# A change to a kernel

A Trainium2 kernel in raw Bass. Each change is traced through the code before it is run; then its result is given, and at the end why.

## The inputs

From the reference program:

~~~python
kernel_name = 'mk_metaformer_d1_conv_nchw128_r2_7d71d3'
_drawn_inputs = setup_inputs
def setup_inputs(seed: int=0):
    np.random.seed(seed)
    _w = jnp.asarray
    def _rec_inputs():
        import jax
        import jax.numpy as jnp
        _gk = jax.random.key(seed)
        x = 7.22e-05 + 1 * jax.random.normal(jax.random.fold_in(_gk, 1), (16, 64, 32, 32), jnp.float32)
        return x
    x = _rec_inputs()
    def _L0_conv_setup():
        import jax, jax.numpy as jnp
        import numpy as np
        from jax import lax
        def _conv2d_nchw(x, w, pad_h):
            return lax.conv_general_dilated(x, w, window_strides=(1, 1), padding=((pad_h, pad_h), (0, 0)), dimension_numbers=('NCHW', 'OIHW', 'NCHW'))
        key = jax.random.key(seed)
        ks = jax.random.split(key, 7)
        B, C, S, W = (16, 64, 32, 32)
        NH = 64
        return {'image': jax.random.normal(ks[0], (B, C, S, W), dtype=jnp.float32), 'w_itos': jax.random.normal(ks[1], (4 * NH, C, 3, 1), dtype=jnp.float32) * 0.05, 'b_itos': jax.random.normal(ks[2], (4 * NH,), dtype=jnp.float32) * 0.05, 'w_stos': jax.random.normal(ks[3], (4 * NH, NH, 3, 1), dtype=jnp.float32) * 0.05, 'b_stos': jax.random.normal(ks[4], (4 * NH,), dtype=jnp.float32) * 0.05, 'h0': jax.random.normal(ks[5], (NH, W, 1), dtype=jnp.float32), 'c0': jax.random.normal(ks[6], (NH, W, 1), dtype=jnp.float32)}
    _L0_conv_all = _L0_conv_setup()
    _L0_conv_in = {k: v for k, v in _L0_conv_all.items() if k in ('w_itos', 'b_itos', 'w_stos', 'b_stos', 'h0', 'c0')}
    del _L0_conv_all
    def _L0_ffn_setup():
        import jax, jax.numpy as jnp
        import numpy as np
        B, S, D, E, H, O, K = (256, 1024, 64, 32, 256, 64, 8)
        key = jax.random.key(seed)
        k0, k1, k2, k3 = jax.random.split(key, 4)
        x = jax.random.normal(k0, (B, S, D), dtype=jnp.float32)
        gate_w = jax.random.normal(k1, (E, D), dtype=jnp.float32) * (1.0 / np.sqrt(D))
        gate_b = jnp.zeros((E,), dtype=jnp.float32)
        weight1 = jax.random.uniform(k2, (E, D + 1, H), dtype=jnp.float32, minval=-1.0, maxval=1.0) * (1.0 / np.sqrt(D + 1))
        weight2 = jax.random.uniform(k3, (E, H + 1, O), dtype=jnp.float32, minval=-1.0, maxval=1.0) * (1.0 / np.sqrt(H + 1))
        return {'x': x, 'gate_w': gate_w, 'gate_b': gate_b, 'weight1': weight1, 'weight2': weight2}
    _L0_ffn_all = _L0_ffn_setup()
    _L0_ffn_in = {k: v for k, v in _L0_ffn_all.items() if k in ('gate_w', 'gate_b', 'weight1', 'weight2')}
    del _L0_ffn_all
    return {'x': x, 'L0_conv_w_itos': _L0_conv_in['w_itos'], 'L0_conv_b_itos': _L0_conv_in['b_itos'], 'L0_conv_w_stos': _L0_conv_in['w_stos'], 'L0_conv_b_stos': _L0_conv_in['b_stos'], 'L0_conv_h0': _L0_conv_in['h0'], 'L0_conv_c0': _L0_conv_in['c0'], 'L0_ffn_gate_w': _L0_ffn_in['gate_w'], 'L0_ffn_gate_b': _L0_ffn_in['gate_b'], 'L0_ffn_weight1': _L0_ffn_in['weight1'], 'L0_ffn_weight2': _L0_ffn_in['weight2']}
def setup_inputs(seed=0):
    import zlib
    import numpy as np
    out = dict(_drawn_inputs(seed))
    spreads = {'L0_ffn_gate_b': (0.0, 0.1)}
    factors = {'L0_conv_b_stos': 3.137,
     'L0_ffn_gate_w': 8.0,
     'L0_ffn_weight1': 8.0,
     'L0_ffn_weight2': 8.0}
    for name, (base, spread) in spreads.items():
        noise = np.random.default_rng([zlib.crc32(name.encode()), seed]).standard_normal(out[name].shape)
        drawn = base * np.exp(spread * noise) if base else spread * noise
        out[name] = jnp.asarray(drawn.astype(out[name].dtype))
    for name, factor in factors.items():
        out[name] = (out[name] * factor).astype(out[name].dtype)
    return out
~~~

## The kernel

This version passes the check below. Parts that the changes do not touch are left out, as marked.

~~~python
from contextlib import ExitStack
import concourse.bass as bass
from concourse import mybir
F32 = mybir.dt.float32
F16 = mybir.dt.float16
ACT = mybir.ActivationFunctionType
ALU = mybir.AluOpType
AX = mybir.AxisListType
B, C, S, W = 16, 64, 32, 32
E, K, H = 32, 8, 256
NB = B // 2
COLS = NB * W
RT = 4
TOK = RT * W
NT = S // RT
NG = NB // 2
QUAD = 4
GATES = 4 * C
GATE_ORDER = (3, 2, 0, 1)
PAD = W + 2
W_STACKS = ((0, 0, 0), (0, 1, 1), (1, 0, 0), (1, 1, 1), (1, 2, 2), (0, 0, 1), (1, 0, 1))
X_PARTS, H_PARTS, X_PAIR, H_PAIR = (0, 1), (2, 3, 4), 5, 6
EPS_CONV, EPS_FFN = 1e-6, 1e-5
DMA = 16
BN = 6
X_LOADS = ((0, 1), (1, 2), (2, 4), (4, 8))
AHEAD = 3
class Tile:
    def __init__(self, n, half, par):
        self.n, self.half, self.par = n, half, par
    def shift(self, d):
        p = self.par + d
        return Tile(self.n + d, self.half + p // 2, p % 2)
def known(v):
    return isinstance(v, int)
def wait(eng, sem, value):
    if not known(value) or value > 0:
        eng.wait_ge(sem, value)
def metaformer(nc, x, w_itos, b_itos, w_stos, b_stos, h0, c0, gate_w, gate_b, w1, w2, out, scratch0, scratch1):
    ctx = ExitStack()
    with ctx:
        def sb(name, shape, dt=F32):
            return ctx.enter_context(nc.sbuf_tensor(name, shape, dt))
        def sem(name):
            return ctx.enter_context(nc.semaphore(name))
        ident = sb("ident", [128, 128])
# ... lines 47 to 59 left out
        w2s = sb("w2s", [128, 2, E, C])
        b2_rows = sb("b2_rows", [E, C])
        b2 = sb("b2", [C, E])
# ... lines 63 to 80 left out
        h32 = sb("h32", [128, 2, COLS])
        cell = sb("cell", [128, 2, COLS])
        fc = sb("fc", [128, COLS])
        ig = sb("ig", [128, COLS])
        x1t = sb("x1t", [128, 2, NB, TOK])
        xtok = sb("xtok", [128, NT, B, C])
        st1 = sb("st1", [128, B, BN])
        v1 = sb("v1", [128, 4, B])
        r1 = sb("r1", [128, B])
        r1t = sb("r1t", [B, TOK])
        rfs = sb("rfs", [128, NT, B])
        rbf = sb("rbf", [128, NG, TOK])
        lgr = sb("lgr", [128, NG, TOK])
        lg = sb("lg", [128, NG, NT, TOK])
        top = sb("top", [128, NG, K])
        top_e = sb("top_e", [128, NG, K])
# ... lines 97 to 99 left out
        rsum = sb("rsum", [128, NG])
        pooled = sg_o[:, :].rearrange("p (g c) -> p g c", c=C)
        pmean = sb("pmean", [128, NG])
        mask = sb("mask", [128, 2])
        rmask = sb("rmask", [128, NG, 2])
        tail_room = x_stks[:, :, :, :, :].rearrange("p a b c k -> p (a b c k)").bitcast(F32)
        unpicked = [tail_room[:, NT * TOK * p:NT * TOK * p + NT * TOK] for p in range(2)]
        y = tail_room[:, 2 * NT * TOK:].rearrange("p (a k) -> p a k", a=2)
        hid = xtok[:, 0:2, :, :].rearrange("p a b c -> p (a b c)").rearrange("p (q h) -> p q h", h=H)
        hid_t = rb_xr[:, :, :].rearrange("p a (q k j) -> p (a q) k j", k=2, j=128)
        pool_t = w_stack[0:C + 1, :, :, :].rearrange("p a n k -> p (a n k)")[:, 0:2 * B * E] \
            .rearrange("p (e i) -> p e i", e=E)
        o_t = h32[0:C, :, :].rearrange("p a (i e) -> p (a i) e", e=E)
        o_blk = cell[:, :, :].rearrange("p a (g h c) -> p (a g) h c", h=2, c=C)
        pick_t = x1t[:, :, :, :]
        psum = [ctx.enter_context(nc.psum_tensor(f"ps{i}", [128, 512], F32)) for i in range(8)]
        ps_of, ps_ig = psum[0:2], psum[2:4]
        ps_t = psum[4:6]
        ps_lg, ps_r = psum[6], psum[7]
        PICK_BANKS = psum[4:6] + psum[0:2]
        HID_BANKS = psum[0:2] + psum[4:6]
        HT_BANKS = psum[2:4] + psum[6:8]
        Y_BANKS = psum
        s_const = sem("s_const")
        s_const2 = sem("s_const2")
        s_wld = sem("s_wld")
        s_wld2 = sem("s_wld2")
        s_mask = sem("s_mask")
# ... lines 128 to 131 left out
        s_lgr = sem("s_lgr")
        s_rsum = sem("s_rsum")
# ... lines 134 to 169 left out
        s_x1f = sem("s_x1f")
        s_ft = sem("s_ft")
        s_xtok = sem("s_xtok")
        s_bn1 = sem("s_bn1")
        s_fin1 = sem("s_fin1")
        s_r1 = sem("s_r1")
        s_rfs = sem("s_rfs")
        s_r1t = sem("s_r1t")
        s_r1c = sem("s_r1c")
        s_scr1 = sem("s_scr1")
        s_rbf = sem("s_rbf")
        s_lg = sem("s_lg")
        s_lgm = sem("s_lgm")
        s_top = sem("s_top")
        s_sub = sem("s_sub")
        s_exp = sem("s_exp")
        s_tope = sem("s_tope")
        s_unp = sem("s_unp")
        s_pick = sem("s_pick")
        s_pt = sem("s_pt")
        s_ptm = sem("s_ptm")
        s_pool = sem("s_pool")
# ... lines 192 to 197 left out
        s_hte = sem("s_hte")
        s_o = sem("s_o")
        s_oe = sem("s_oe")
        s_ot = sem("s_ot")
        s_ob = sem("s_ob")
        s_y = sem("s_y")
        s_ye = sem("s_ye")
        s_out = [sem(f"s_out{p}") for p in range(2)]
        x_cm = x.rearrange("(a b) c s w -> a c b (s w)", a=2)
        out_cm = out.rearrange("(a b) c s w -> a c b (s w)", a=2)
        NSTK = 6
        def half(h):
            return slice(C * h, C * h + C)
        def hi_rows(h):
            return slice(C * h, C * h + C)
        def lo_rows(h):
            return slice(C * (1 - h), C * (1 - h) + C)
        block = ctx.enter_context(nc.Block())
        @block.sync
        def _(q):
            def load_x_in(t):
                q.wait_ge(s_p0t, 2 * t.n)
                for h in range(2):
                    q.dma_start(x_in[half(h), :, :], x_cm[h, :, :, bass.ds(t.n * TOK, TOK)]).then_inc(s_xin, DMA)
            def store_r0(t):
                q.wait_ge(s_r0c, t.n)
                q.dma_start(scratch0[t.par], r0t[:, t.par, :]).then_inc(s_scr0, DMA)
            def spread_r0(t):
                q.wait_ge(s_scr0, DMA * t.n)
                for h in range(2):
                    q.dma_start(rb[half(h), :, :], scratch0[t.par].rearrange("(b h) t -> h b t", h=2)[h]
                                .partition_broadcast(C)).then_inc(s_rb, DMA)
            def stack_x(t):
                for h in range(2):
                    q.wait_ge(s_xhi, 2 * t.n + h + 1)
                    hi = x_parts[t.par][h][hi_rows(h), :, :]
                    pair, below = x_pair[t.par][h], x_pair[1 - t.par][h]
                    q.dma_start(pair[0:C, 1:RT, :], hi[:, 0:RT - 1, :]).then_inc(s_stk, DMA)
                    q.dma_start(pair[C:2 * C, :, :], hi).then_inc(s_stk, DMA)
                    q.dma_start(below[0:C, 0:1, :], hi[:, RT - 1:RT, :]).then_inc(s_stk, DMA)
            def spread_r1(t):
                q.wait_ge(s_r1c, t.n + 1)
                q.dma_start(scratch1[:, :], r1t[:, :]).then_inc(s_scr1, DMA)
                q.wait_ge(s_scr1, DMA * (t.n + 1))
                r_g = scratch1.rearrange("(g q) t -> q g t", q=QUAD)
                for k in range(QUAD):
                    q.dma_start(rbf[E * k:E * k + E, :, :], r_g[k].partition_broadcast(E)).then_inc(s_rbf, DMA)
            def keep_x1(t):
                q.wait_ge(s_x1, RT * (t.n + 1))
                q.dma_start(xc[:, :, bass.ds(t.n, 1), :], x1t[:, t.par, :, :].unsqueeze(2)).then_inc(s_x1f, DMA)
            def phase(t, first=False, left=AHEAD):
                if not first and left >= AHEAD:
                    load_x_in(t.shift(AHEAD))
                if not first:
                    keep_x1(t.shift(-1))
                if left > 0:
                    stack_x(t.shift(1))
                if left > 1:
                    store_r0(t.shift(2))
                    spread_r0(t.shift(2))
                if not first:
                    spread_r1(t.shift(-1))
            t0, t7 = Tile(0, 0, 0), Tile(NT - 1, (NT - 1) // 2, 1)
            def load_x(k):
                a, b = X_LOADS[k]
                for h in range(2):
                    q.dma_start(xc[half(h), :, a:b, :], x_cm[h, :, :, a * TOK:b * TOK]
                                .rearrange("c b (n t) -> c b n t", t=TOK)).then_inc(s_x[k], DMA)
# ... lines 266 to 295 left out
            for left in (2, 1, 0):
                phase(t7.shift(-left), left=left)
            keep_x1(t7)
            spread_r1(t7)
            q.dma_start(w1s[:, :, :], w1.rearrange("e k h -> k e h")).then_inc(s_w12, DMA)
            for k in range(2):
                q.dma_start(w2s[:, k, :, :], w2[:, 128 * k:128 * k + 128, :].rearrange("e k o -> k e o")) \
                    .then_inc(s_w12, DMA)
            for b in range(NB):
                q.wait_ge(s_ye, 2 * b + 2)
                for h in range(2):
                    q.dma_start(out_cm[h, :, b, :], y[half(h), b % 2, :]).then_inc(s_out[b % 2], DMA)
            for p in range(2):
                q.wait_ge(s_out[p], DMA * NB)
        @block.gpsimd
        def _(p):
            p.memset(gw_rows[:, :], 0.0).then_inc(s_zero, 1)
            p.memset(ident[:, :], 0.0).then_inc(s_const, 1)
            p.wait_ge(s_const, 1)
            p.affine_select(out=ident[:, :], in_=ident[:, :], compare_op=ALU.not_equal, fill=1.0,
# ... lines 316 to 325 left out
            def rsqrt0(t):
                p.wait_ge(s_fin0, 5 * (t.n + 1))
                if known(t.n) and t.n == 2:
                    p.wait_ge(s_xs, 2)
                elif not known(t.n) or t.n > 2:
                    p.wait_ge(s_r0t, t.n - 2)
                p.tensor_tensor(r0[:, t.par, :], v0[:, t.par, 1, :], pow_exp[:, :], ALU.pow).then_inc(s_r0, 1)
            def rsqrt1(t):
                p.wait_ge(s_fin1, 5 * (t.n + 1))
                p.tensor_tensor(r1[:, :], v1[:, 1, :], pow_exp[:, :], ALU.pow).then_inc(s_r1, 1)
            def residual(t, i):
                n = RT * t.n + i
                p.wait_ge(s_h32, n + 1)
                rows = slice(W * i, W * i + W)
                p.tensor_tensor(x1t[:, t.par, :, rows].unsqueeze(2), xc[:, :, bass.ds(t.n, 1), rows],
                                h32[:, i % 2, :].rearrange("p (b w) -> p b w", w=W).unsqueeze(2), ALU.add) \
                    .then_inc(s_x1, 1)
            def scale_logits(t):
                p.wait_ge(s_lgr, t.n + 1)
                p.wait_ge(s_rbf, QUAD * DMA * (t.n + 1))
                p.tensor_tensor(lg[:, :, bass.ds(t.n, 1), :], lgr[:, :, :].unsqueeze(2), rbf[:, :, :].unsqueeze(2),
                                ALU.mult).then_inc(s_lgm, 1)
# ... lines 348 to 355 left out
            def lo_of_x(t):
                p.wait_ge(s_xhi, 2 * t.n + 1)
                p.tensor_tensor(x_parts[t.par][0][lo_rows(0), :, :],
                                xr[half(0), :, :, :].rearrange("p s b w -> p s (b w)"),
                                x_parts[t.par][0][hi_rows(0), :, :], ALU.subtract).then_inc(s_xlo[0], 1)
            def phase(t, first=False, left=AHEAD):
                residual(t, 0)
                if left > 0:
                    scale_rows(t.shift(1), t.n)
                residual(t, 1)
                if not first:
                    rsqrt1(t.shift(-1))
                if left > 0:
                    if first:
                        p.wait_ge(s_x1, 2)
                    else:
                        p.wait_ge(s_r1, t.n)
                    lo_of_x(t.shift(1))
                    p.wait_ge(s_xlo[0], t.n + 2)
                residual(t, 2)
                residual(t, 3)
                if left >= AHEAD:
                    rsqrt0(t.shift(AHEAD))
                if not first:
                    p.wait_ge(s_x1f, DMA * t.n)
                    scale_logits(t.shift(-1))
            t0, t7 = Tile(0, 0, 0), Tile(NT - 1, (NT - 1) // 2, 1)
# ... lines 383 to 396 left out
            for left in (2, 1, 0):
                phase(t7.shift(-left), left=left)
            rsqrt1(t7)
            scale_logits(t7)
        @block.scalar
        def _(a):
            def hi_of_x0():
                for h in range(2):
                    for k in range(2):
                        a.wait_ge(s_xst, k + 1)
                        ins = a.activation(x_parts[0][h][hi_rows(h), :, 4 * W * k:4 * W * k + 4 * W]
                                           .rearrange("p s (b w) -> p s b w", w=W),
                                           ps_t[k][half(h), :].rearrange("p (b s w) -> p s b w", s=RT, w=W), ACT.Copy)
                    ins.then_inc(s_xhi, 1)
            def hi_of_x(t):
                a.wait_ge(s_conv, RT * t.n - 3)
                for h in range(2):
                    a.wait_ge(s_xr, t.n)
                    a.activation(x_parts[t.par][h][hi_rows(h), :, :],
                                 xr[half(h), :, :, :].rearrange("p s b w -> p s (b w)"), ACT.Copy).then_inc(s_xhi, 1)
            def hi_part(n, slot, par):
                for h in range(2):
                    a.activation(h_stk[par][h][hi_rows(h), :, 1:W + 1],
                                 h32[half(h), slot, :].rearrange("p (b w) -> p b w", w=W), ACT.Copy) \
                        .then_inc(s_hhi, 1)
# ... lines 422 to 437 left out
            def keep_tokens(t):
                for k in range(2):
                    a.wait_ge(s_ft, 2 * t.n + k + 1)
                    a.activation(xtok[:, bass.ds(t.n, 1), 8 * k:8 * k + 8, :].rearrange("p t b c -> p t (b c)"),
                                 ps_t[k][:, :].unsqueeze(1), ACT.Copy).then_inc(s_xtok, 1)
            def keep_logits(t):
                a.wait_ge(s_lg, t.n + 1)
                a.activation(lgr[:, :, :].rearrange("p g t -> p (g t)"), ps_lg[:, :], ACT.Copy).then_inc(s_lgr, 1)
            def phase(t, first=False, left=AHEAD):
                step(t, 0, between=None if first else t.shift(-1))
                step(t, 1)
                if left > 0:
                    hi_of_x(t.shift(1))
                step(t, 2)
                if not first:
                    keep_logits(t.shift(-1))
                step(t, 3)
# ... lines 455 to 471 left out
            keep_tokens(t7)
            a.wait_ge(s_lgm, NT - 1)
            keep_logits(t7)
            for g in range(NG):
                a.wait_ge(s_sub, 2 * g + 2)
                tokens = lg[:, g, :, :].rearrange("p t k -> p (t k)")
                a.activation(tokens, tokens, ACT.Exp, bias=gb_sub[:, g:g + 1], accum_out=esum[:, g:g + 1]) \
                    .then_inc(s_exp, 1)
                a.activation(top_e[:, g, :], top[:, g, :], ACT.Exp, bias=gb_sub[:, g:g + 1]).then_inc(s_exp, 1)
            a.wait_ge(s_po, 1)
            a.wait_ge(s_const2, 2)
            a.activation(pool_t[0:C, :, 0:B], psum[3][0:C, :].rearrange("p (i e) -> p e i", e=E), ACT.Copy) \
                .then_inc(s_pot, 1)
            for k in range(4):
                a.wait_ge(s_hid, k + 1)
                a.activation(hid[:, 2 * k:2 * k + 2, :].rearrange("p q h -> p (q h)"), HID_BANKS[k][:, :], ACT.Gelu) \
                    .then_inc(s_gelu, 1)
        @block.vector
        def _(v):
            def variances(t, st, var, s_bn, count, s_fin, eps):
                v.wait_ge(s_bn, count)
                v.tensor_tensor(var[:, 0, :], st[:, :, 1], st[:, :, 4], ALU.subtract).then_inc(s_fin, 1)
                v.tensor_scalar(var[:, 1, :], st[:, :, 2], 1.0 / C, eps, ALU.mult, ALU.add).then_inc(s_fin, 1)
                v.wait_ge(s_fin, 5 * t.n + 2)
                v.scalar_tensor_tensor(var[:, 2, :], var[:, 0, :], 0.25, var[:, 0, :], ALU.mult, ALU.mult) \
                    .then_inc(s_fin, 1)
                v.scalar_tensor_tensor(var[:, 3, :], st[:, :, 5], 1.0 / C, var[:, 1, :], ALU.mult, ALU.add) \
                    .then_inc(s_fin, 1)
                v.wait_ge(s_fin, 5 * t.n + 4)
                v.tensor_tensor(var[:, 1, :], var[:, 2, :], var[:, 3, :], ALU.add).then_inc(s_fin, 1)
            def stats0(t, banks):
                for k in range(2):
                    if k == 0 and (not known(t.n) or t.n > 1):
                        v.wait_ge(s_r0, t.n - 1)
                    v.wait_ge(s_p0t, 2 * t.n + k + 1)
                    for b in range(8):
                        ins = v.bn_stats(st0[:, t.par, 8 * k + b, :], banks[k][:, C * b:C * b + C])
                    ins.then_inc(s_bn0, 1)
            def variances0(t):
                variances(t, st0[:, t.par, :, :], v0[:, t.par, :, :], s_bn0, 2 * t.n + 2, s_fin0, EPS_CONV)
            def scale_tokens0():
                v.wait_ge(s_r0, 1)
                for k in range(2):
                    v.tensor_tensor(xtok[:, 0, 8 * k:8 * k + 8, :], ps_t[k][:, :].rearrange("p (b c) -> p b c", c=C),
                                    r0[:, 0, 8 * k:8 * k + 8].unsqueeze(2).to_broadcast([128, 8, C]), ALU.mult) \
                        .then_inc(s_xs, 1)
            def keep_r0t(t):
                v.wait_ge(s_r0t, t.n)
                if not known(t.n) or t.n > 2:
                    v.wait_ge(s_scr0, DMA * (t.n - 2))
                v.tensor_copy(r0t[:, t.par, :], ps_r[0:B, 0:TOK]).then_inc(s_r0c, 1)
# ... lines 523 to 532 left out
            def lo_of_x(t):
                v.wait_ge(s_xhi, 2 * t.n + 2)
                v.tensor_tensor(x_parts[t.par][1][lo_rows(1), :, :],
                                xr[half(1), :, :, :].rearrange("p s b w -> p s (b w)"),
                                x_parts[t.par][1][hi_rows(1), :, :], ALU.subtract).then_inc(s_xlo[1], 1)
# ... lines 538 to 561 left out
            def stats1(t):
                v.wait_ge(s_xtok, 2 * t.n + 2)
                for b in range(B):
                    ins = v.bn_stats(st1[:, b, :], xtok[:, bass.ds(t.n, 1), b, :].rearrange("p t c -> p (t c)"))
                ins.then_inc(s_bn1, 1)
                variances(t, st1, v1, s_bn1, t.n + 1, s_fin1, EPS_FFN)
            def keep_r1(t):
                v.wait_ge(s_r1, t.n + 1)
                v.tensor_copy(rfs[:, bass.ds(t.n, 1), :], r1[:, :].unsqueeze(1)).then_inc(s_rfs, 1)
                v.wait_ge(s_r1t, t.n + 1)
                v.tensor_copy(r1t[:, :], ps_r[0:B, 0:TOK]).then_inc(s_r1c, 1)
            def phase(t, first=False, left=AHEAD):
                ahead = t.shift(AHEAD)
                for i in range(RT):
                    step(t, i)
                    if i == 1 and left > 1:
                        keep_r0t(t.shift(2))
                    if i == 0 and not first:
                        stats1(t.shift(-1))
                    if i == 1 and left >= AHEAD:
                        stats0(ahead, ps_t)
                    if i == 2 and not first:
                        keep_r1(t.shift(-1))
                    if i == 2 and left > 0:
                        lo_of_x(t.shift(1))
                    if i == 3 and left >= AHEAD:
                        variances0(ahead)
            t0, t7 = Tile(0, 0, 0), Tile(NT - 1, (NT - 1) // 2, 1)
            for k in range(QUAD):
                for h in range(2):
                    v.memset(mask[E * k:E * k + E, h:h + 1], float(k % 2 == h)).then_inc(s_mask, 1)
            for t, banks in ((t0, ps_t), (t0.shift(1), psum[6:8])):
                stats0(t, banks)
                variances0(t)
            scale_tokens0()
            v.wait_ge(s_wld, 4 * DMA)
            for m in range(2):
                v.tensor_reduce(w_mean[:, m, :], w_rows[:, m, 0, :].rearrange("p (c k) -> p k c", k=3)[:, 0:2, :],
                                AX.X, ALU.add).then_inc(s_wstep, 1)
            v.wait_ge(s_wstep, 2)
            v.tensor_scalar(w_mean[:, :, :], w_mean[:, :, :], 1.0 / C, None, ALU.mult).then_inc(s_wstep, 1)
# ... lines 603 to 641 left out
            for left in (2, 1, 0):
                phase(t7.shift(-left), left=left)
            stats1(t7)
            keep_r1(t7)
            def tokens(g):
                return lg[:, g, :, :].rearrange("p t k -> p (t k)")
            def best(g):
                v.max(top[:, g, :], tokens(g)).then_inc(s_top, 1)
                v.wait_ge(s_top, g + 1)
                v.tensor_tensor(gb_max[:, g:g + 1], top[:, g, 0:1], gbias[:, :], ALU.add).then_inc(s_sub, 1)
                v.wait_ge(s_sub, 2 * g + 1)
                v.tensor_tensor(gb_sub[:, g:g + 1], gbias[:, :], gb_max[:, g:g + 1], ALU.subtract).then_inc(s_sub, 1)
            def pick(g):
                v.wait_ge(s_exp, 2 * g + 2)
                wait(v, s_pick, g - 1)
                v.match_replace(unpicked[g % 2], top_e[:, g, :], tokens(g), 0.0).then_inc(s_unp, 1)
                v.reciprocal(rsum[:, g:g + 1], esum[:, g:g + 1]).then_inc(s_rsum, 1)
                v.wait_ge(s_unp, g + 1)
                v.tensor_tensor(tokens(g), tokens(g), unpicked[g % 2], ALU.subtract).then_inc(s_pick, 1)
            def keep_picks(g):
                wait(v, s_pool, g - 1)
                for k in range(2):
                    v.wait_ge(s_pt, 2 * g + k + 1)
                    scale = rfs[:, 4 * k:4 * k + 4, QUAD * g:QUAD * g + QUAD].unsqueeze(3) \
                        .to_broadcast([128, 4, QUAD, E])
                    v.tensor_tensor(pick_t[:, g % 2, 4 * k:4 * k + 4, :].rearrange("p t (q e) -> p t q e", e=E),
                                    PICK_BANKS[2 * (g % 2) + k][:, :].rearrange("p (t q e) -> p t q e", q=QUAD, e=E),
                                    scale, ALU.mult).then_inc(s_ptm, 1)
            v.wait_ge(s_lgm, NT)
            v.wait_ge(s_x1f, DMA * NT)
            best(0)
            best(1)
            pick(0)
            best(2)
            pick(1)
            keep_picks(0)
            best(3)
            pick(2)
            keep_picks(1)
            pick(3)
            keep_picks(2)
            keep_picks(3)
            v.wait_ge(s_pool, NG)
            v.wait_ge(s_rsum, NG)
            v.tensor_tensor(pooled[:, :, :], psum[2][:, 0:NG * C].rearrange("p (g c) -> p g c", c=C),
                            rsum[:, :].unsqueeze(2).to_broadcast([128, NG, C]), ALU.mult).then_inc(s_pe, 1)
            v.wait_ge(s_mask, 2 * QUAD)
            v.tensor_tensor(rmask[:, :, :], rsum[:, :].unsqueeze(2).to_broadcast([128, NG, 2]),
                            mask[:, :].unsqueeze(1).to_broadcast([128, NG, 2]), ALU.mult).then_inc(s_rsum, 1)
            v.wait_ge(s_pe, 1)
            v.tensor_reduce(pmean[:, :], pooled[:, :, :], AX.X, ALU.add).then_inc(s_pe, 1)
            v.wait_ge(s_pe, 2)
            v.scalar_tensor_tensor(pooled[:, :, :], pmean[:, :].unsqueeze(2).to_broadcast([128, NG, C]), -1.0 / C,
                                   pooled[:, :, :], ALU.mult, ALU.add).then_inc(s_pe, 1)
            for k in range(4):
                v.wait_ge(s_ht, k + 1)
                v.tensor_copy(hid_t[:, 2 * k:2 * k + 2, :, :].rearrange("p q k j -> p (q k j)"), HT_BANKS[k][:, :]) \
                    .then_inc(s_hte, 1)
            v.wait_ge(s_o, 1)
            v.tensor_tensor(o_t[:, :, :], psum[0][0:C, :].rearrange("p (e i) -> p i e", i=B),
                            b2[:, :].unsqueeze(1).to_broadcast([C, B, E]), ALU.add).then_inc(s_oe, 1)
            v.wait_ge(s_ot, 1)
            v.wait_ge(s_rsum, NG + 1)
            v.tensor_tensor(o_blk[:, :, :, :],
                            psum[1][:, 0:NG * C].rearrange("p (g c) -> p g c", c=C).unsqueeze(2)
                            .to_broadcast([128, NG, 2, C]),
                            rmask[:, :, :].unsqueeze(3).to_broadcast([128, NG, 2, C]), ALU.mult).then_inc(s_ob, 1)
            for n in range(2 * NB):
                b, k = n // 2, n % 2
                v.wait_ge(s_y, n + 1)
                if b >= 2 and k == 0:
                    v.wait_ge(s_out[b % 2], 2 * DMA * (b // 2))
                v.tensor_tensor(y[:, b % 2, 512 * k:512 * k + 512], Y_BANKS[n % 8][:, :],
                                xc[:, b, 4 * k:4 * k + 4, :].rearrange("p t k -> p (t k)"), ALU.add).then_inc(s_ye, 1)
        @block.tensor
        def _(pe):
            def turn(out_, in_, rows):
                return pe.transpose(out_, in_, ident[0:rows, 0:rows])
            def conv_rows(t, i):
# ... lines 721 to 758 left out
            def turn_in(banks, image):
                for k in range(2):
                    for b in range(4):
                        ins = turn(banks[k][:, 128 * b:128 * b + 128], image(4 * k + b), 128)
                    ins.then_inc(s_p0t, 1)
            def turn_r0(t):
                pe.wait_ge(s_r0, t.n + 1)
                turn(ps_r[0:B, 0:TOK], r0[:, t.par, :], 128).then_inc(s_r0t, 1)
            def turn_x1(t):
                pe.wait_ge(s_x1, RT * (t.n + 1))
                for k in range(2):
                    for b in range(4):
                        ins = turn(ps_t[k][:, 128 * b:128 * b + 128], x1t[:, t.par, 4 * k + b, :], 128)
                    ins.then_inc(s_ft, 1)
            def logits(t):
                for g in range(NG):
                    for j in range(2):
                        ins = pe.matmul(ps_lg[C * j:C * j + C, TOK * g:TOK * g + TOK], gw[:, :],
                                        x1t[:, t.par, 2 * g + j, :], start=g == 0, stop=g == NG - 1)
                ins.then_inc(s_lg, 1)
            def turn_r1(t):
                pe.wait_ge(s_r1, t.n + 1)
                turn(ps_r[0:B, 0:TOK], r1[:, :], 128).then_inc(s_r1t, 1)
            def phase(t, first=False, left=AHEAD):
                for i in range(RT):
                    conv_state(t, i, between=None if first or i else t.shift(-1))
                    if i == 1 and left >= AHEAD:
                        if first:
                            pe.wait_ge(s_bn0, 2 * AHEAD)
                            turn_in(ps_t, lambda b: xc[:, b, AHEAD, :])
                        else:
                            pe.wait_ge(s_xtok, 2 * t.n)
                            pe.wait_ge(s_xin, 2 * DMA * t.n)
                            turn_in(ps_t, lambda b: x_in[:, b, :])
                    if i == 1 and not first:
                        logits(t.shift(-1))
                    if i < RT - 1:
                        conv_rows(t, i + 1)
                    elif left > 0:
                        conv_rows(t.shift(1), 0)
                    if i == 0 and left > 1:
                        turn_r0(t.shift(2))
                    if i == 2 and not first:
                        if left > 1:
                            pe.wait_ge(s_r0c, t.n + 2)
                        turn_r1(t.shift(-1))
# ... lines 805 to 839 left out
                phase(t7.shift(-left), left=left)
            turn_x1(t7)
            logits(t7)
            turn_r1(t7)
            def turn_picks(g):
                pe.wait_ge(s_pick, g + 1)
                wait(pe, s_ptm, 2 * (g - 1))
                for k in range(2):
                    for m in range(4):
                        ins = turn(PICK_BANKS[2 * (g % 2) + k][:, 128 * m:128 * m + 128], lg[:, g, 4 * k + m, :], 128)
                    ins.then_inc(s_pt, 1)
            def pool(g):
                pe.wait_ge(s_ptm, 2 * g + 2)
                for m in range(NT):
                    for k in range(QUAD):
                        ins = pe.matmul(psum[2][E * k:E * k + E, C * g:C * g + C], pick_t[:, g % 2, m, E * k:E * k + E],
                                        xtok[:, m, QUAD * g + k, :], start=g + m == 0,
                                        stop=g == NG - 1 and m == NT - 1)
                ins.then_inc(s_pool, 1)
            turn_picks(0)
            for g in range(NG):
# ... lines 861 to 879 left out
                    ins = turn(HT_BANKS[k][:, 128 * m:128 * m + 128],
                               hid[:, 2 * k + m // 2, 128 * (m % 2):128 * (m % 2) + 128], 128)
                ins.then_inc(s_ht, 1)
            for e in range(E):
                if e % 8 == 0:
                    pe.wait_ge(s_hte, e // 8 + 1)
                for k in range(2):
                    ins = pe.matmul(psum[0][0:C, B * e:B * e + B], w2s[:, k, e, :],
                                    hid_t[:, e // QUAD, k, E * (e % QUAD):E * (e % QUAD) + B],
                                    start=e + k == 0, stop=e == E - 1 and k == 1)
            ins.then_inc(s_o, 1)
            pe.wait_ge(s_oe, 1)
            for g in range(NG):
                ins = turn(psum[1][:, C * g:C * g + C],
                           o_t[:, QUAD * g:QUAD * g + QUAD, :].rearrange("p i e -> p (i e)"), C)
            ins.then_inc(s_ot, 1)
            pe.wait_ge(s_ob, 1)
            for n in range(2 * NB):
                b, k = n // 2, n % 2
                g, j = b // 2, b % 2
                if n >= 8 and k == 0:
                    pe.wait_ge(s_ye, n - 6)
                pe.matmul(Y_BANKS[n % 8][:, :], o_blk[C * j:C * j + C, g, :, :].rearrange("p h c -> p (h c)"),
                          lg[C * j:C * j + C, g, 4 * k:4 * k + 4, :].rearrange("p t k -> p (t k)"),
                          start=True, stop=True).then_inc(s_y, 1)
_INS = ["x", "L0_conv_w_itos", "L0_conv_b_itos", "L0_conv_w_stos", "L0_conv_b_stos", "L0_conv_h0", "L0_conv_c0",
        "L0_ffn_gate_w", "L0_ffn_gate_b", "L0_ffn_weight1", "L0_ffn_weight2"]
def kernel(**inputs):
# ... lines 908 to 912 left out
    for name in _INS:
        a = np.ascontiguousarray(inputs[name])
        arrays[f"in_{name}"] = a
        args.append(nc.dram_tensor(f"in_{name}", a.shape, F32, kind="ExternalInput").ap())
    args.append(nc.dram_tensor("out", (B, C, S, W), F32, kind="ExternalOutput").ap())
    args.append(nc.dram_tensor("scratch0", (2, B, TOK), F32, kind="Internal").ap())
    args.append(nc.dram_tensor("scratch1", (B, TOK), F32, kind="Internal").ap())
# ... lines 920 to 923 left out
~~~

## The check

Each version is built for the chip and then run in the instruction-level simulator with its race detector on. The run must end, and the outputs must be finite and agree with the reference within bounds. A version can fail by a data race, a semaphore race, a deadlock, NaN or inf, wrong values, a read of memory that it has not written, or a refusal by the build. The simulator fills memory that was never written with NaN and refuses most reads of bytes that still belong to an earlier tile. The race detector takes semaphore waits and drains, with what follows from them, as order. Queue order serves between TensorE's matmuls and transposes, except in the row-tile case below; on another engine it does not order a compute instruction's write after an earlier compute instruction's read, whatever the distance. It also counts as data races, when nothing orders them, two engines on one PSUM bank and 32-partition quadrant, reads included; two matmuls from different row tiles of one tiling mode into one bank and quadrant; and two Pool instructions in which different Q7 cores both read or both write the same 16 partitions, the cores being counted from each operand's start partition. A wait on an engine's compute instruction covers its earlier compute instructions. Most reads of SBUF or PSUM bytes last written under another tensor's name are refused, padding included.

## Change 1, to the kernel above

~~~diff
--- before.py
+++ after.py
@@ -21,6 +21,7 @@
 W_STACKS = ((0, 0, 0), (0, 1, 1), (1, 0, 0), (1, 1, 1), (1, 2, 2), (0, 0, 1), (1, 0, 1))
 X_PARTS, H_PARTS, X_PAIR, H_PAIR = (0, 1), (2, 3, 4), 5, 6
 EPS_CONV, EPS_FFN = 1e-6, 1e-5
+YS = 4
 DMA = 16
 BN = 6
 X_LOADS = ((0, 1), (1, 2), (2, 4), (4, 8))
@@ -88,7 +89,6 @@
         v1 = sb("v1", [128, 4, B])
         r1 = sb("r1", [128, B])
         r1t = sb("r1t", [B, TOK])
-        rfs = sb("rfs", [128, NT, B])
         rbf = sb("rbf", [128, NG, TOK])
         lgr = sb("lgr", [128, NG, TOK])
         lg = sb("lg", [128, NG, NT, TOK])
@@ -100,17 +100,18 @@
         rsum = sb("rsum", [128, NG])
         pooled = sg_o[:, :].rearrange("p (g c) -> p g c", c=C)
         pmean = sb("pmean", [128, NG])
-        mask = sb("mask", [128, 2])
-        rmask = sb("rmask", [128, NG, 2])
+        mask = sb("mask", [128, QUAD])
+        rmask = sb("rmask", [128, NG, QUAD])
         tail_room = x_stks[:, :, :, :, :].rearrange("p a b c k -> p (a b c k)").bitcast(F32)
-        unpicked = [tail_room[:, NT * TOK * p:NT * TOK * p + NT * TOK] for p in range(2)]
-        y = tail_room[:, 2 * NT * TOK:].rearrange("p (a k) -> p a k", a=2)
+        unpicked = [tail_room[:, NT * TOK * g:NT * TOK * g + NT * TOK] for g in range(NG)]
+        y = tail_room.rearrange("p (a k) -> p a k", a=YS)
         hid = xtok[:, 0:2, :, :].rearrange("p a b c -> p (a b c)").rearrange("p (q h) -> p q h", h=H)
         hid_t = rb_xr[:, :, :].rearrange("p a (q k j) -> p (a q) k j", k=2, j=128)
         pool_t = w_stack[0:C + 1, :, :, :].rearrange("p a n k -> p (a n k)")[:, 0:2 * B * E] \
             .rearrange("p (e i) -> p e i", e=E)
-        o_t = h32[0:C, :, :].rearrange("p a (i e) -> p (a i) e", e=E)
-        o_blk = cell[:, :, :].rearrange("p a (g h c) -> p (a g) h c", h=2, c=C)
+        o_img = h32[:, :, :].rearrange("p a k -> p (a k)")
+        o_t = lgr[0:C, :, :].rearrange("p g (i e) -> p (g i) e", e=E)
+        o_blk = x1t[:, 0, :, :].rearrange("p b k -> p (b k)").rearrange("p (g q c) -> p g q c", g=NG, q=QUAD)
         pick_t = x1t[:, :, :, :]
         psum = [ctx.enter_context(nc.psum_tensor(f"ps{i}", [128, 512], F32)) for i in range(8)]
         ps_of, ps_ig = psum[0:2], psum[2:4]
@@ -119,7 +120,9 @@
         PICK_BANKS = psum[4:6] + psum[0:2]
         HID_BANKS = psum[0:2] + psum[4:6]
         HT_BANKS = psum[2:4] + psum[6:8]
-        Y_BANKS = psum
+        OT_BANKS = (psum[1], psum[4])
+        OB_BANK = psum[5]
+        Y_BANKS = psum[6:8] + psum[2:4] + psum[0:2] + psum[4:6]
         s_const = sem("s_const")
         s_const2 = sem("s_const2")
         s_wld = sem("s_wld")
@@ -173,19 +176,21 @@
         s_bn1 = sem("s_bn1")
         s_fin1 = sem("s_fin1")
         s_r1 = sem("s_r1")
-        s_rfs = sem("s_rfs")
+        s_xts = sem("s_xts")
+        s_rb1 = sem("s_rb1")
         s_r1t = sem("s_r1t")
         s_r1c = sem("s_r1c")
         s_scr1 = sem("s_scr1")
         s_rbf = sem("s_rbf")
         s_lg = sem("s_lg")
         s_lgm = sem("s_lgm")
+        s_lgm7 = sem("s_lgm7")
         s_top = sem("s_top")
         s_sub = sem("s_sub")
         s_exp = sem("s_exp")
         s_tope = sem("s_tope")
         s_unp = sem("s_unp")
-        s_pick = sem("s_pick")
+        s_pick = [sem(f"s_pick{g}") for g in range(NG)]
         s_pt = sem("s_pt")
         s_ptm = sem("s_ptm")
         s_pool = sem("s_pool")
@@ -202,7 +207,9 @@
         s_ob = sem("s_ob")
         s_y = sem("s_y")
         s_ye = sem("s_ye")
-        s_out = [sem(f"s_out{p}") for p in range(2)]
+        s_oi = sem("s_oi")
+        s_oie = sem("s_oie")
+        s_out = [sem(f"s_out{p}") for p in range(YS)]
         x_cm = x.rearrange("(a b) c s w -> a c b (s w)", a=2)
         out_cm = out.rearrange("(a b) c s w -> a c b (s w)", a=2)
         NSTK = 6
@@ -296,7 +303,6 @@
             for left in (2, 1, 0):
                 phase(t7.shift(-left), left=left)
             keep_x1(t7)
-            spread_r1(t7)
             q.dma_start(w1s[:, :, :], w1.rearrange("e k h -> k e h")).then_inc(s_w12, DMA)
             for k in range(2):
                 q.dma_start(w2s[:, k, :, :], w2[:, 128 * k:128 * k + 128, :].rearrange("e k o -> k e o")) \
@@ -304,9 +310,9 @@
             for b in range(NB):
                 q.wait_ge(s_ye, 2 * b + 2)
                 for h in range(2):
-                    q.dma_start(out_cm[h, :, b, :], y[half(h), b % 2, :]).then_inc(s_out[b % 2], DMA)
-            for p in range(2):
-                q.wait_ge(s_out[p], DMA * NB)
+                    q.dma_start(out_cm[h, :, b, :], y[half(h), b % YS, :]).then_inc(s_out[b % YS], DMA)
+            for p in range(YS):
+                q.wait_ge(s_out[p], 2 * DMA * NB // YS)
         @block.gpsimd
         def _(p):
             p.memset(gw_rows[:, :], 0.0).then_inc(s_zero, 1)
@@ -333,6 +339,11 @@
             def rsqrt1(t):
                 p.wait_ge(s_fin1, 5 * (t.n + 1))
                 p.tensor_tensor(r1[:, :], v1[:, 1, :], pow_exp[:, :], ALU.pow).then_inc(s_r1, 1)
+            def scale_tokens(t):
+                p.wait_ge(s_r1, t.n + 1)
+                here = xtok[:, bass.ds(t.n, 1), :, :].rearrange("p t b c -> p (t b) c")
+                p.tensor_tensor(here, here, r1[:, :].unsqueeze(2).to_broadcast([128, B, C]), ALU.mult) \
+                    .then_inc(s_xts, 1)
             def residual(t, i):
                 n = RT * t.n + i
                 p.wait_ge(s_h32, n + 1)
@@ -373,6 +384,8 @@
                     lo_of_x(t.shift(1))
                     p.wait_ge(s_xlo[0], t.n + 2)
                 residual(t, 2)
+                if not first:
+                    scale_tokens(t.shift(-1))
                 residual(t, 3)
                 if left >= AHEAD:
                     rsqrt0(t.shift(AHEAD))
@@ -397,7 +410,11 @@
             for left in (2, 1, 0):
                 phase(t7.shift(-left), left=left)
             rsqrt1(t7)
-            scale_logits(t7)
+            scale_tokens(t7)
+            for g in range(NG - 1):
+                p.wait_ge(s_unp, g + 1)
+                tokens = lg[:, g, :, :].rearrange("p t k -> p (t k)")
+                p.tensor_tensor(tokens, tokens, unpicked[g], ALU.subtract).then_inc(s_pick[g], 1)
         @block.scalar
         def _(a):
             def hi_of_x0():
@@ -472,12 +489,28 @@
             keep_tokens(t7)
             a.wait_ge(s_lgm, NT - 1)
             keep_logits(t7)
-            for g in range(NG):
+            def exponentials(g):
                 a.wait_ge(s_sub, 2 * g + 2)
                 tokens = lg[:, g, :, :].rearrange("p t k -> p (t k)")
                 a.activation(tokens, tokens, ACT.Exp, bias=gb_sub[:, g:g + 1], accum_out=esum[:, g:g + 1]) \
                     .then_inc(s_exp, 1)
                 a.activation(top_e[:, g, :], top[:, g, :], ACT.Exp, bias=gb_sub[:, g:g + 1]).then_inc(s_exp, 1)
+            def keep_picks(g):
+                if g == 0:
+                    a.wait_ge(s_x1f, DMA * NT)
+                if g > 1:
+                    a.wait_ge(s_pool, g - 1)
+                for k in range(2):
+                    a.wait_ge(s_pt, 2 * g + k + 1)
+                    a.activation(pick_t[:, g % 2, 4 * k:4 * k + 4, :].rearrange("p t e -> p (t e)"),
+                                 PICK_BANKS[2 * (g % 2) + k][:, :], ACT.Copy).then_inc(s_ptm, 1)
+            exponentials(0)
+            exponentials(1)
+            exponentials(2)
+            keep_picks(0)
+            exponentials(3)
+            for g in range(1, NG):
+                keep_picks(g)
             a.wait_ge(s_po, 1)
             a.wait_ge(s_const2, 2)
             a.activation(pool_t[0:C, :, 0:B], psum[3][0:C, :].rearrange("p (i e) -> p e i", e=E), ACT.Copy) \
@@ -486,6 +519,8 @@
                 a.wait_ge(s_hid, k + 1)
                 a.activation(hid[:, 2 * k:2 * k + 2, :].rearrange("p q h -> p (q h)"), HID_BANKS[k][:, :], ACT.Gelu) \
                     .then_inc(s_gelu, 1)
+            a.wait_ge(s_oi, 1)
+            a.activation(o_img[:, :], psum[0][:, :], ACT.Copy).then_inc(s_oie, 1)
         @block.vector
         def _(v):
             def variances(t, st, var, s_bn, count, s_fin, eps):
@@ -567,7 +602,6 @@
                 variances(t, st1, v1, s_bn1, t.n + 1, s_fin1, EPS_FFN)
             def keep_r1(t):
                 v.wait_ge(s_r1, t.n + 1)
-                v.tensor_copy(rfs[:, bass.ds(t.n, 1), :], r1[:, :].unsqueeze(1)).then_inc(s_rfs, 1)
                 v.wait_ge(s_r1t, t.n + 1)
                 v.tensor_copy(r1t[:, :], ps_r[0:B, 0:TOK]).then_inc(s_r1c, 1)
             def phase(t, first=False, left=AHEAD):
@@ -588,8 +622,8 @@
                         variances0(ahead)
             t0, t7 = Tile(0, 0, 0), Tile(NT - 1, (NT - 1) // 2, 1)
             for k in range(QUAD):
-                for h in range(2):
-                    v.memset(mask[E * k:E * k + E, h:h + 1], float(k % 2 == h)).then_inc(s_mask, 1)
+                for q in range(QUAD):
+                    v.memset(mask[E * k:E * k + E, q:q + 1], float(k == q)).then_inc(s_mask, 1)
             for t, banks in ((t0, ps_t), (t0.shift(1), psum[6:8])):
                 stats0(t, banks)
                 variances0(t)
@@ -653,41 +687,31 @@
                 v.tensor_tensor(gb_sub[:, g:g + 1], gbias[:, :], gb_max[:, g:g + 1], ALU.subtract).then_inc(s_sub, 1)
             def pick(g):
                 v.wait_ge(s_exp, 2 * g + 2)
-                wait(v, s_pick, g - 1)
-                v.match_replace(unpicked[g % 2], top_e[:, g, :], tokens(g), 0.0).then_inc(s_unp, 1)
+                v.match_replace(unpicked[g], top_e[:, g, :], tokens(g), 0.0).then_inc(s_unp, 1)
                 v.reciprocal(rsum[:, g:g + 1], esum[:, g:g + 1]).then_inc(s_rsum, 1)
-                v.wait_ge(s_unp, g + 1)
-                v.tensor_tensor(tokens(g), tokens(g), unpicked[g % 2], ALU.subtract).then_inc(s_pick, 1)
-            def keep_picks(g):
-                wait(v, s_pool, g - 1)
-                for k in range(2):
-                    v.wait_ge(s_pt, 2 * g + k + 1)
-                    scale = rfs[:, 4 * k:4 * k + 4, QUAD * g:QUAD * g + QUAD].unsqueeze(3) \
-                        .to_broadcast([128, 4, QUAD, E])
-                    v.tensor_tensor(pick_t[:, g % 2, 4 * k:4 * k + 4, :].rearrange("p t (q e) -> p t q e", e=E),
-                                    PICK_BANKS[2 * (g % 2) + k][:, :].rearrange("p (t q e) -> p t q e", q=QUAD, e=E),
-                                    scale, ALU.mult).then_inc(s_ptm, 1)
-            v.wait_ge(s_lgm, NT)
-            v.wait_ge(s_x1f, DMA * NT)
+            v.wait_ge(s_lgr, NT)
+            v.wait_ge(s_rb1, 1)
+            v.tensor_tensor(lg[:, :, NT - 1, :], lgr[:, :, :], psum[0][:, :].rearrange("p (g t) -> p g t", t=TOK),
+                            ALU.mult).then_inc(s_lgm7, 1)
+            v.wait_ge(s_lgm7, 1)
+            v.wait_ge(s_lgm, NT - 1)
             best(0)
             best(1)
             pick(0)
             best(2)
             pick(1)
-            keep_picks(0)
             best(3)
             pick(2)
-            keep_picks(1)
             pick(3)
-            keep_picks(2)
-            keep_picks(3)
+            v.wait_ge(s_unp, NG)
+            v.tensor_tensor(tokens(NG - 1), tokens(NG - 1), unpicked[NG - 1], ALU.subtract).then_inc(s_pick[NG - 1], 1)
             v.wait_ge(s_pool, NG)
             v.wait_ge(s_rsum, NG)
             v.tensor_tensor(pooled[:, :, :], psum[2][:, 0:NG * C].rearrange("p (g c) -> p g c", c=C),
                             rsum[:, :].unsqueeze(2).to_broadcast([128, NG, C]), ALU.mult).then_inc(s_pe, 1)
-            v.wait_ge(s_mask, 2 * QUAD)
-            v.tensor_tensor(rmask[:, :, :], rsum[:, :].unsqueeze(2).to_broadcast([128, NG, 2]),
-                            mask[:, :].unsqueeze(1).to_broadcast([128, NG, 2]), ALU.mult).then_inc(s_rsum, 1)
+            v.wait_ge(s_mask, QUAD * QUAD)
+            v.tensor_tensor(rmask[:, :, :], rsum[:, :].unsqueeze(2).to_broadcast([128, NG, QUAD]),
+                            mask[:, :].unsqueeze(1).to_broadcast([128, NG, QUAD]), ALU.mult).then_inc(s_rsum, 1)
             v.wait_ge(s_pe, 1)
             v.tensor_reduce(pmean[:, :], pooled[:, :, :], AX.X, ALU.add).then_inc(s_pe, 1)
             v.wait_ge(s_pe, 2)
@@ -697,21 +721,23 @@
                 v.wait_ge(s_ht, k + 1)
                 v.tensor_copy(hid_t[:, 2 * k:2 * k + 2, :, :].rearrange("p q k j -> p (q k j)"), HT_BANKS[k][:, :]) \
                     .then_inc(s_hte, 1)
-            v.wait_ge(s_o, 1)
-            v.tensor_tensor(o_t[:, :, :], psum[0][0:C, :].rearrange("p (e i) -> p i e", i=B),
-                            b2[:, :].unsqueeze(1).to_broadcast([C, B, E]), ALU.add).then_inc(s_oe, 1)
+            for m in range(2):
+                v.wait_ge(s_o, m + 1)
+                v.tensor_tensor(o_t[:, :, B * m:B * m + B].rearrange("p i (q j) -> p i q j", j=QUAD),
+                                OT_BANKS[m][0:C, :].rearrange("p (q j i) -> p i q j", q=4, j=QUAD)[:, 0:B, :, :],
+                                b2[:, B * m:B * m + B].rearrange("p (q j) -> p q j", j=QUAD).unsqueeze(1)
+                                .to_broadcast([C, B, 4, QUAD]), ALU.add).then_inc(s_oe, 1)
             v.wait_ge(s_ot, 1)
             v.wait_ge(s_rsum, NG + 1)
-            v.tensor_tensor(o_blk[:, :, :, :],
-                            psum[1][:, 0:NG * C].rearrange("p (g c) -> p g c", c=C).unsqueeze(2)
-                            .to_broadcast([128, NG, 2, C]),
-                            rmask[:, :, :].unsqueeze(3).to_broadcast([128, NG, 2, C]), ALU.mult).then_inc(s_ob, 1)
+            for g in range(NG):
+                v.tensor_tensor(o_blk[:, g, :, :], OB_BANK[:, C * g:C * g + C].unsqueeze(1).to_broadcast([128, QUAD, C]),
+                                rmask[:, g, :].unsqueeze(2).to_broadcast([128, QUAD, C]), ALU.mult).then_inc(s_ob, 1)
             for n in range(2 * NB):
                 b, k = n // 2, n % 2
                 v.wait_ge(s_y, n + 1)
-                if b >= 2 and k == 0:
-                    v.wait_ge(s_out[b % 2], 2 * DMA * (b // 2))
-                v.tensor_tensor(y[:, b % 2, 512 * k:512 * k + 512], Y_BANKS[n % 8][:, :],
+                if b >= YS and k == 0:
+                    v.wait_ge(s_out[b % YS], 2 * DMA * (b // YS))
+                v.tensor_tensor(y[:, b % YS, 512 * k:512 * k + 512], Y_BANKS[n % 8][:, :],
                                 xc[:, b, 4 * k:4 * k + 4, :].rearrange("p t k -> p (t k)"), ALU.add).then_inc(s_ye, 1)
         @block.tensor
         def _(pe):
@@ -840,9 +866,15 @@
                 phase(t7.shift(-left), left=left)
             turn_x1(t7)
             logits(t7)
-            turn_r1(t7)
+            pe.wait_ge(s_r1, NT)
+            for g in range(NG):
+                for q in range(QUAD):
+                    ins = pe.matmul(psum[0][E * q:E * q + E, TOK * g:TOK * g + TOK],
+                                    r1[:, QUAD * g + q:QUAD * g + q + 1].to_broadcast([128, E]), ident[:, :],
+                                    start=g == 0, stop=g == NG - 1)
+            ins.then_inc(s_rb1, 1)
             def turn_picks(g):
-                pe.wait_ge(s_pick, g + 1)
+                pe.wait_ge(s_pick[g], 1)
                 wait(pe, s_ptm, 2 * (g - 1))
                 for k in range(2):
                     for m in range(4):
@@ -850,6 +882,7 @@
                     ins.then_inc(s_pt, 1)
             def pool(g):
                 pe.wait_ge(s_ptm, 2 * g + 2)
+                pe.wait_ge(s_xts, NT)
                 for m in range(NT):
                     for k in range(QUAD):
                         ins = pe.matmul(psum[2][E * k:E * k + E, C * g:C * g + C], pick_t[:, g % 2, m, E * k:E * k + E],
@@ -880,27 +913,34 @@
                     ins = turn(HT_BANKS[k][:, 128 * m:128 * m + 128],
                                hid[:, 2 * k + m // 2, 128 * (m % 2):128 * (m % 2) + 128], 128)
                 ins.then_inc(s_ht, 1)
-            for e in range(E):
-                if e % 8 == 0:
-                    pe.wait_ge(s_hte, e // 8 + 1)
+            for q in range(E // QUAD):
+                if q % 2 == 0:
+                    pe.wait_ge(s_hte, q // 2 + 1)
                 for k in range(2):
-                    ins = pe.matmul(psum[0][0:C, B * e:B * e + B], w2s[:, k, e, :],
-                                    hid_t[:, e // QUAD, k, E * (e % QUAD):E * (e % QUAD) + B],
-                                    start=e + k == 0, stop=e == E - 1 and k == 1)
-            ins.then_inc(s_o, 1)
-            pe.wait_ge(s_oe, 1)
+                    for j in range(QUAD):
+                        ins = pe.matmul(psum[0][E * j:E * j + E, C * q:C * q + C], hid_t[:, q, k, E * j:E * j + E],
+                                        w2s[:, k, QUAD * q + j, :], start=q + k == 0,
+                                        stop=q == E // QUAD - 1 and k == 1)
+            ins.then_inc(s_oi, 1)
+            pe.wait_ge(s_oie, 1)
+            for m in range(2):
+                for q in range(4):
+                    ins = turn(OT_BANKS[m][0:C, 128 * q:128 * q + 128], o_img[:, C * (4 * m + q):][:, 0:C], 128)
+                ins.then_inc(s_o, 1)
+            pe.wait_ge(s_oe, 2)
             for g in range(NG):
-                ins = turn(psum[1][:, C * g:C * g + C],
+                ins = turn(OB_BANK[:, C * g:C * g + C],
                            o_t[:, QUAD * g:QUAD * g + QUAD, :].rearrange("p i e -> p (i e)"), C)
             ins.then_inc(s_ot, 1)
-            pe.wait_ge(s_ob, 1)
             for n in range(2 * NB):
                 b, k = n // 2, n % 2
                 g, j = b // 2, b % 2
+                if n % 4 == 0:
+                    pe.wait_ge(s_ob, 1 if n == 0 else NG)
                 if n >= 8 and k == 0:
                     pe.wait_ge(s_ye, n - 6)
-                pe.matmul(Y_BANKS[n % 8][:, :], o_blk[C * j:C * j + C, g, :, :].rearrange("p h c -> p (h c)"),
-                          lg[C * j:C * j + C, g, 4 * k:4 * k + 4, :].rearrange("p t k -> p (t k)"),
+                pe.matmul(Y_BANKS[n % 8][:, :], o_blk[:, g, 2 * j:2 * j + 2, :].rearrange("p h c -> p (h c)"),
+                          lg[:, g, 4 * k:4 * k + 4, :].rearrange("p t k -> p (t k)"),
                           start=True, stop=True).then_inc(s_y, 1)
 _INS = ["x", "L0_conv_w_itos", "L0_conv_b_itos", "L0_conv_w_stos", "L0_conv_b_stos", "L0_conv_h0", "L0_conv_c0",
         "L0_ffn_gate_w", "L0_ffn_gate_b", "L0_ffn_weight1", "L0_ffn_weight2"]
~~~

### Trace

1. The diff, hunk by hunk.
- Constants: `YS = 4`. `rfs` goes, and `mask` and `rmask` widen to QUAD columns.
- Views: `unpicked` gets four slots and `y` four. `o_img` is on `h32`, `o_t` on `lgr`, `o_blk` on `x1t`. `OT_BANKS`, `OB_BANK` and `Y_BANKS` name banks.
- Semaphores: `s_rfs` goes. `s_xts`, `s_rb1`, `s_lgm7`, `s_oi` and `s_oie` come. `s_pick` and `s_out` become lists of four.
- Sync: `spread_r1(t7)` goes, and output slots are taken mod YS.
- Pool: `scale_tokens` is added in `phase` and at the tail. `scale_logits(t7)` goes, and three subtractions of `unpicked` come.
- Scalar: `exponentials`, `keep_picks` and a copy of psum[0] into `o_img`.
- Vector: the `rfs` copy goes from `keep_r1`. The mask memsets change. The last logits tile is multiplied from psum[0]. `keep_picks` leaves, and the `o_t`, `o_blk` and `y` steps change.
- Tensor: `turn_r1(t7)` is replaced by 16 matmuls into psum[0]. `pool` gets a wait, the second expert matmul is transposed, and the last matmul contracts over 128 rows.

2. `scale_tokens(t)` on Pool waits `s_r1 >= t.n + 1` and rewrites `xtok` tile t in place. `stats1(t)` reads that tile on Vector. Its statistics raise `s_bn1`, then `s_fin1` to 5(t+1), which `rsqrt1(t)` waits for before raising `s_r1`. So the reads come first. The writer `keep_tokens` is covered by `s_xtok`. Trips: in the phase for t=1 tile 0 is scaled, at t=4 tile 3, at t=7 tile 6, and the tail scales tile 7. That makes `s_xts` 8, which is what `pool` waits for.

3. Can `rsqrt1(t)` overwrite `r1` while `scale_tokens(t-1)` still reads it? Pool's queue does not order that write. Taking t=1: in phase 1, `scale_tokens(0)` precedes `residual(t, 3)`, which raises `s_x1` to 8. `turn_x1(1)` waits for 8, then `s_ft`, `keep_tokens`, `s_xtok`, `stats1(1)` and `s_fin1` lead to `rsqrt1(1)`. A wait on residual 3 covers the earlier Pool instruction, so the write is ordered.

4. The new matmuls into psum[0]: the stationary operand is one column of `r1` broadcast to 32 columns and the moving operand is `ident`. The result is r1[t, b] on 32 partitions. Each quadrant q has its own `start` at g=0, and the zero region is bank by quadrant as the Trainium skill's PSUM page has it, so no quadrant clears another. All use K=128, hence one row tile. The last earlier readers of psum[0] belong to the recurrence. `turn_x1(t7)` has waited `s_x1 >= 32`, which follows the last `s_h32`; the reads in `step` are left out, so that part rests on unseen lines.

5. The removals need their waits listed.
- `spread_r1(t7)` waited `s_r1c >= 8` and raised `s_scr1` and `s_rbf`. `scale_logits(t7)` was the only consumer of the eighth `s_rbf` round, and it is gone.
- `scale_logits(t7)` gave the eighth `s_lgm`. Vector now waits `s_lgm >= NT - 1` = 7, fed by phases 1 to 7.
- `turn_r1(t7)` gave `.then_inc(s_r1t, 1)`. The waiter on that semaphore is `keep_r1`: `v.wait_ge(s_r1t, t.n + 1)`.

6. Does the Vector block still call `keep_r1(t7)`? The printed Vector tail is `for left in (2, 1, 0):`, `phase(...)`, `stats1(t7)`, `keep_r1(t7)`, then `def tokens(g):`. Lines 603 to 641 are left out before it, so the loop is line 642, `stats1(t7)` is 644 and `keep_r1(t7)` is 645. The hunk headers are `-588,8 +622,8`, which ends at 595, and `-653,41 +687,31`. Both start with an offset of 34, so no line between 596 and 652 was altered. Line 645 stays.

7. Counting `s_r1t`: `turn_r1(t.shift(-1))` runs in Tensor's `phase` at `i == 2 and not first`. Phases 1, 2, ..., 7 give tiles 0, 1, ..., 6, which makes seven increments. Phase 0 gives none. The new block increments only `s_rb1`. Could a left-out line raise it an eighth time? In the passing code seven phase calls plus the tail call made eight, matching `keep_r1` waits of 1 to 8. An extra early call would need an `r1` that no rsqrt had yet made, since `turn_r1(t)` waits `s_r1 >= t.n + 1`. Within lines 805 to 839 stand Tensor's prologue and the phase calls, and the diff adds nothing there.

8. On Vector after phase 7: `stats1(t7)` completes and `s_fin1` reaches 40. Pool's `rsqrt1(t7)` raises `s_r1` to 8. `keep_r1(t7)` passes `v.wait_ge(s_r1, 8)`, then stands at `v.wait_ge(s_r1t, 8)` with the value 7. Tensor performs its 16 matmuls and stops at `pe.wait_ge(s_pick[0], 1)`. That needs `s_unp` from Vector's `match_replace`, which is behind the stuck wait. Scalar stands at `s_sub >= 2`, Pool at `s_unp >= 1`, and Sync at `s_ye >= 2`. Nothing else raises `s_r1t`.

9. Does anything fail earlier? The mask memsets start at partitions 0, 32, 64 and 96, 16 in all, and `s_mask` is waited for 16. No `rfs` reader remains. The `x_stks` views: four slots of 1024 fp32 for `unpicked` and for `y` cover the same 4096 that the old 2+2 did. The new operands touch PSUM only from Tensor, Scalar and Vector; Pool's subtraction reads SBUF alone. `o_img[:, C*(4m+q):][:, 0:C]` reaches at most column 512, in range. The three `s_pick[g]` on Pool and the fourth on Vector are separate semaphores.

10. The remaining tail, briefly: `s_ob` is waited as 1 for n=0 to 3, which read only g=0, and as 4 afterwards. `y` slot reuse at b=4 waits `s_out[0] >= 32`, two DMAs of 16. These close but are not reached.

11. Weighing: the phases' new access, in-place scaling of `xtok`, is ordered by `s_r1`. The Vector wait of 8 on `s_r1t` with seven producers left is met on every schedule, before any output is stored. The forecast is a run that hangs, with Vector in `keep_r1(t7)` and the other queues behind it.

Verdict before the run: it deadlocks (chance of passing: 3 in 100).

### Result

The version deadlocked.

~~~text
DeadlockException: Deadlock detected!
simulate(): machine quiescent with 50 timeline(s) still parked — deadlock:
  core 0 I-1074: parked on SemWait { wait: SyncWait { sync_type: semaphore, id: 167, ant_name: Some("s_sub"), wait_mode: sem_ge_imm, wait_value: Some(2), wait_reg: None }, receive_overhead_ns: 8 }
  core 0 I-2339: parked on SemWait { wait: SyncWait { sync_type: semaphore, id: 159, ant_name: Some("s_r1t"), wait_mode: sem_ge_imm, wait_value: Some(8), wait_reg: None }, receive_overhead_ns: 7 }
  core 0 I-285: parked on SemWait { wait: SyncWait { sync_type: semaphore, id: 190, ant_name: Some("s_ye"), wait_mode: sem_ge_imm, wait_value: Some(2), wait_reg: None }, receive_overhead_ns: 0 }
[cut]
~~~

## Trying a fix

Steps 5 to 8 found this. Message line I-2339 is Vector's `s_r1t` wait for 8 in `keep_r1(t7)`; the change removed the eighth producer, `turn_r1(t7)`. Line I-1074 is Scalar's `s_sub` wait for 2, queued behind it. The leftover call's `r1t` has no consumer, so it must go.

~~~diff
--- before.py
+++ after.py
@@ -677,5 +677,4 @@
                 phase(t7.shift(-left), left=left)
             stats1(t7)
-            keep_r1(t7)
             def tokens(g):
                 return lg[:, g, :, :].rearrange("p t k -> p (t k)")
~~~

Seven `keep_r1` calls then meet seven `turn_r1` increments. Vector goes from `stats1(t7)` to `s_lgr` and `s_rb1`, which Scalar and Tensor raise without it. Tensor's wait for eight on `s_r1` follows `stats1(t7)`, so psum[0] is free of earlier Vector reads. The risk is the tail that never ran: views over `x_stks`, `lgr` and `x1t`, reordered banks, and left-out lines. The printed waits and indices there agree, which favours a pass. Chance of passing: 82 in 100.

The patched version passed the check.

The pass confirms that the eighth `s_r1t` wait was the fault and that the new tail, run here to its end for the first time, holds in the check; the patched version was not run on a chip. The patch cures the fault: it adds no order and gives up nothing of the change, since the dropped copy fed nothing. The tail's hunks passed together, so none is proven alone.

## Why change 1 failed

A wait whose value exceeds all the increments its semaphore can get never ends; the rule comes from the code and the message. In the passing kernel Tensor's tail call `turn_r1(t7)` supplied the last increment. A chip would hang too, since the Trainium skill's page on debugging hangs names unsatisfiable semaphore waits as a cause; not run.

The trace in hindsight. The forecast was right. Steps 5 to 8 decided it: the removed producer, the surviving call, the count, and the chain behind it. The message confirms Vector's, Scalar's and Sync's places; those that step 8 gives Tensor and Pool are not in its printed part. Step 4 rests partly on the left-out `step`, and step 7 touches left-out Tensor lines; the message settles the latter. The patched version's pass means that the check found no fault in the tail that steps 9 and 10 went through and the failing run did not reach.

To carry over. When a change removes an increment of a semaphore, count the increments that remain and compare every wait on it, on every engine, with that count. A wait that needs more must go, be lowered as the one on `s_lgm` was, or get its increment from elsewhere.
